# A change to a kernel

A Trainium2 kernel in raw Bass. Each change is traced through the code before it is run; then its result is given, and at the end why.

## The inputs

From the reference program:

~~~python
kernel_name = 'mk_prb_d2_jaxref_r8_c8ced8'
~~~

The reference program's inputs, by name, type and shape:

~~~text
L0_attn_x: float32 [2, 512, 256]
L0_attn_Wq: float32 [256, 128]
L0_attn_Wk: float32 [256, 128]
L0_attn_Wkg1: float32 [256, 16]
L0_attn_Wkg2: float32 [16, 128]
L0_attn_bkg2: float32 [128]
L0_attn_Wv: float32 [256, 256]
L0_attn_Wg: float32 [256, 256]
L0_attn_bg: float32 [256]
L0_attn_Wo: float32 [256, 256]
L0_attn_ln1_w: float32 [256]
L0_attn_ln2_w: float32 [256]
L0_attn_W1: float32 [256, 704]
L0_attn_W3: float32 [256, 704]
L0_attn_W2: float32 [704, 256]
L0_ffn_w_gate_up: float32 [2048, 256]
L0_ffn_w_proj: float32 [256, 1024]
L1_attn_w_qkv: float32 [256, 768]
L1_attn_b_qkv: float32 [768]
L1_attn_w_out: float32 [256, 256]
L1_attn_b_out: float32 [256]
L1_ffn_Wq: float32 [256, 256]
L1_ffn_Wk: float32 [256, 256]
L1_ffn_Wv: float32 [256, 256]
L1_ffn_Wo: float32 [256, 256]
L1_ffn_w_ln1: float32 [256]
L1_ffn_w_ln2: float32 [256]
L1_ffn_Wr: float32 [8, 256]
L1_ffn_Wg: float32 [8, 512, 256]
L1_ffn_Wu: float32 [8, 512, 256]
L1_ffn_Wd: float32 [8, 256, 512]
~~~

## The kernel

This version passes the check below. Parts that the changes do not touch are left out, as marked.

~~~python
import math
import numpy as np
import concourse.bass as bass
from concourse import mybir
from concourse.alu_op_type import AluOpType as ALU
F32 = mybir.dt.float32
F32R = mybir.dt.float32r
BF16 = mybir.dt.bfloat16
I32 = mybir.dt.int32
U32 = mybir.dt.uint32
ACT = mybir.ActivationFunctionType
AX = mybir.AxisListType
# ... lines 13 to 15 left out
CH = 512
NC = 2
TPC = CH // P
NT = NC * TPC
# ... lines 20 to 26 left out
NE = 8
# ... lines 28 to 38 left out
def jobs():
    out, at = [], 0
    for name, n in SEGMENTS:
        for c in range(0, n, STG):
            m = min(STG, n - c)
            out.append((name, c, m, at + c))
# ... lines 45 to 48 left out
BLOCKS = 2 * NC * CH // P + NE - 1
ROW = D + 2
EW = 3072
NYS = 4
EARLY = 3
XGA = 11
XG_PARTS = [(0, NC * CH // P), (NC * CH // P, NC * CH // P + XGA), (NC * CH // P + XGA, BLOCKS)]
ROUTE = [("tri", P), ("ones", P), ("carry", NE * NT), ("blocks", BLOCKS), ("ln2", D)]
CONST = [("ident", P), ("sel", 8 * P), ("selt", 15 * H), ("rope", TPC * 8), ("iota", 8), ("one", 2), ("mask", P)]
class Tally:
    def __init__(self, sem, order):
        self.sem, self.order, self.n = sem, order, 0
    def tick(self, key):
        self.n += 1
        known = self.order.setdefault(key, self.n)
        assert known == self.n, (key, known, self.n)
        return self.sem, 1
    def upto(self, key):
        return self.sem, self.order.get(key, 1)
def build(nc, orders, w_pack, t_pack, c_pack, r_pack, e_pack, vec_pack, bias_pack, x_in, out):
    from contextlib import ExitStack
    ctx = ExitStack()
    with ctx:
        tallies = {}
        def tally(name):
            tallies[name] = Tally(ctx.enter_context(nc.semaphore(name)), orders.setdefault(name, {}))
            return tallies[name]
        def sem(name):
            return ctx.enter_context(nc.semaphore(name))
        cursor = [(nc.sbuf_base + 31) // 32 * 32]
        limit = nc.sbuf_usable_end
        def at(name, shape, dt, offset):
            return nc.alloc_sbuf_tensor_at(name, [P, *shape], dt, offset=offset)
        def size(shape, dt):
            n = math.prod(shape) * (2 if dt == BF16 else 4)
            return (n + 31) // 32 * 32
        def sb(name, shape, dt):
            o = cursor[0]
            cursor[0] = o + size(shape, dt)
            assert cursor[0] <= limit, (name, cursor[0], limit)
            return at(name, shape, dt, o)
        ident = sb("ident", [P], F32)
        rope = sb("rope", [TPC, 8], F32)
        iota8 = sb("iota8", [8], F32)
        one = sb("one", [2], F32)
        maskf = sb("maskf", [P], F32)
        identb = sb("identb", [P], BF16)
        maskb = sb("maskb", [P], BF16)
        vec = sb("vec", [16], F32)
        bias = sb("bias", [1280], F32)
        X = sb("X", [NT, D], F32)
        rows = sb("rows", [NT, ROW], F32)
        XN = rows[:, :, 0:D]
        xa_at = cursor[0]
        XA = sb("XA", [NT, D], F32)
        xt_at = cursor[0]
        XTh = sb("XTh", [KC, NC * CH], F32R)
        XTl = sb("XTl", [KC, NC * CH], F32R)
        x1_at = cursor[0]
        X1h = sb("X1h", [KC, NC * CH], F32R)
        X1l = sb("X1l", [KC, NC * CH], F32R)
        NSTG = 3
        stg = sb("stg", [NSTG, STG], F32)
        mlp_at = cursor[0]
        sg = sb("sg", [2, CH], F32)
        hm = sb("hm", [3, CH], F32)
        ah = sb("ah", [3, CH], F32R)
        al = sb("al", [3, CH], F32R)
        st6 = sb("st6", [TPC, 6], F32)
        mv = sb("mv", [TPC, 2], F32)
        small = sb("small", [12, 64], F32)
        m8 = sb("m8", [TPC, 8], F32)
        i8 = sb("i8", [TPC, 8], U32)
        region = cursor[0]
        def plan(items, start):
            o, made = start, {}
            for name, shape, dt in items:
                made[name] = at(name, shape, dt, o)
# ... lines 127 to 133 stand in the diff
        m1, _ = plan([("w1h", [2, SWH], F32R), ("w1l", [2, SWH], F32R), ("w3h", [2, SWH], F32R),
                      ("w3l", [2, SWH], F32R)], ffw_at)
        qka_at = o
        m2, o = plan([("QT", [NC * CH], F32), ("KT", [NC * CH], F32), ("AT", [NC * CH], F32)], o)
        m3, _ = plan([("w2h", [6, D], F32R), ("w2l", [6, D], F32R)], qka_at)
        names0 = []
        for n, c in (("kg1", 256), ("q", 256), ("k", 256), ("v", 512), ("kg2", 128), ("g", 512), ("o", 512)):
            names0 += [(n + "h", [c], F32R), (n + "l", [c], F32R)]
        proj_w_at = o
        o_w_at = proj_w_at + 15 * 1024
        m4, o = plan(names0 + [("sel", [8, P], F32R), ("selt", [15 * H], F32), ("KGh", [CH], F32R), ("KGl", [CH], F32R),
                      ("sq", [1, CH], F32), ("acc", [2, CH], F32)], o)
        m5, o1 = plan([("OT", [2, CH], F32), ("otok", [TPC, D], F32), ("cen", [TPC, D], F32)], proj_w_at)
        assert o1 <= o_w_at
        m6, o2 = plan([("wf", [2, CH], F32), ("wb", [CH], BF16), ("ab", [2, CH], BF16), ("sgn", [2, CH], BF16),
                       ("ms", [2, CH], BF16), ("wq", [2, CH], BF16)], o)
        L0 = {**r0, **m0, **m1, **m2, **m3, **m4, **m5, **m6}
        slot_at = [region + 50176, region]
        stacks = []
        for s in range(2):
            q, o = plan([(f"Qs{s}", [H, CH], BF16), (f"Ks{s}", [H, CH], BF16)], slot_at[s])
            stacks.append((q[f"Qs{s}"], q[f"Ks{s}"]))
        qkv_w, _ = plan([("qkv0h", [2 * 768], F32R), ("qkv0l", [2 * 768], F32R), ("qkv1h", [2 * 768], F32R),
                         ("qkv1l", [2 * 768], F32R)], slot_at[1])
        l1, o = plan([("Va0", [NT, H, 17], F32), ("Va1", [NT, H, 17], F32)], region + 32768)
        o = slot_at[0] + 32768
        l1b, o1 = plan([("PTb", [4, 1280], F32), ("lgT", [CH], F32), ("lgs", [TPC, 8], F32),
                        ("Osb", [CH], F32), ("mtok", [TPC, 12], BF16), ("mT", [2, CH], BF16),
                        ("route", [sum(n for _, n in ROUTE)], F32), ("blank", [D], F32), ("choice", [NT, 2], F32),
                        ("share", [2, NT], F32), ("hot", [2, NE, NT], F32), ("both", [NE * NT], F32),
                        ("upto", [NE * NT], F32), ("before", [NE * NT], F32), ("place", [2, NE, NT], F32),
                        ("counts", [4, NE], F32), ("within", [BLOCKS, NE], F32), ("slot", [2, NT], F32), ("slot_i", [2, NT], U32)], o)
        l1a, _ = plan([("P3", [2, 3, 4, CH], BF16)], o)
        l1c, o2 = plan([("qkt", [3, CH], F32), ("rr", [2, CH], F32), ("rt", [2, 4, 4, 8], F32), ("P3c", [4, CH], BF16)], mlp_at)
        p3x, _ = plan([("P3x", [2, 4, CH], BF16)], xa_at)
        wo_w, _ = plan([("wo0h", [512], F32R), ("wo0l", [512], F32R), ("wo1h", [512], F32R), ("wo1l", [512], F32R),
                        ("wrh", [256], F32R), ("wrl", [256], F32R)], x1_at)
        pta, o = plan([("PTa", [4, 1280], F32)], mlp_at)
        l1d, o = plan([("spare", [BLOCKS, 2], F32), ("ranks", [6, NE], F32), ("by_rank", [NE, NE], F32), ("load_i", [NE], I32),
                       ("places", [2, BLOCKS], F32), ("place_i", [BLOCKS], I32), ("ones_row", [CH], BF16)], o)
        assert o <= mlp_at + 22528
        moe, _ = plan([("wall", [NE * EW], F32)], region + 4608)
        m, _ = plan([("xga", [XGA, ROW], F32)], region + 103424)
        moe.update(m)
        m, o = plan([("bsg", [2, EI], F32), ("bhm", [2, EI], F32), ("hT", [2, EI], F32), ("xh", [2, KC, P], F32R),
                      ("xl", [2, KC, P], F32R)], mlp_at)
        assert o <= mlp_at + 20480
        moe.update(m)
        m, o = plan([("wh", [2, 2, KC, EI], F32R), ("wl", [2, 2, KC, EI], F32R), ("xgc", [BLOCKS - XGA - NT, ROW], F32)], xt_at)
        assert o <= mlp_at
        moe.update(m)
        m, _ = plan([("yt", [2, NT, D], F32)], region + 4608)
        moe.update(m)
        m, _ = plan([("ys", [NYS, D], F32)], xa_at)
        moe.update(m)
        wall = moe["wall"]
        def block_rows_of(i):
            if i < NT:
                return rows[:, i, :]
            if i < XGA + NT:
                return moe["xga"][:, i - NT, :]
            return moe["xgc"][:, i - XGA - NT, :]
        L1 = {**l1, **p3x, **l1a, **l1b, **l1c, **l1d, **pta}
        CONSTS = 16 * (len(CONST) + 2)
        Wh, Wl = {}, {}
        for n in ("kg1", "q", "k", "v", "g", "kg2", "o"):
            Wh[n], Wl[n] = L0[n + "h"], L0[n + "l"]
        for n in ("w1", "w3", "w2"):
            Wh[n], Wl[n] = L0[n + "h"], L0[n + "l"]
# ... lines 203 to 211 left out
        banks = [ctx.enter_context(nc.psum_tensor(f"bank{i}", [P, CH], F32)) for i in range(8)]
# ... lines 213 to 217 left out
        s_stg = [sem(f"stage{i}_loaded") for i in range(NSTG)]
# ... lines 219 to 242 left out
        sgl = tally("silu_g_ready")
        t_abs = tally("ternary_abs")
        t_done = tally("ternary_weights")
        t_put = tally("ternary_stored")
        t_sgn = tally("ternary_signed")
        ug = tally("gla_update")
        sc = tally("gla_state")
        qs = tally("gla_readout")
        red = tally("gla_reduced")
        ot_copied = tally("gla_out_copied")
        g_sq = tally("group_squares")
        sgr = tally("gate_silu")
        hmr = tally("hidden_ready")
        ahr = tally("hidden_high")
        alr = tally("hidden_low")
        sqr = tally("hidden_square")
        accr = tally("square_sum")
        accr2 = tally("square_sum_dve")
        y = tally("mlp_out")
        ydone = tally("mlp_out_taken")
        tok = tally("token_rows")
        qk_act = tally("qk_rows_copied")
        rotated = tally("qk_rotated")
        p_h = tally("part_high")
        p_r = tally("part_rest")
        p_m = tally("part_mid")
        p_l = tally("part_low")
        v_ready = tally("v_rows")
        ones_set = tally("v_ones")
        mx = tally("row_max")
        mxp = tally("row_max_parts")
        mT_ready = tally("row_max_rows")
        ex = tally("probabilities")
        pv = tally("attention_sums")
        o_sb = tally("attention_copied")
        xbias = tally("out_bias_added")
        x_sum = tally("residual_summed")
        gate_e = tally("router_exp")
        setup = tally("constants_cast")
        blank_set = tally("blank_row_set")
        mixed = tally("choices_marked")
        placed = tally("slots_ready")
        share_set = tally("row_shares_set")
        wsh = tally("block_weights_high")
        wsl = tally("block_weights_low")
        bxh = tally("block_rows_high")
        bxl = tally("block_rows_low")
        bgate = tally("block_gate")
        bhid = tally("block_hidden")
        bht = tally("block_hidden_turned")
        by = tally("block_result")
        summed = tally("output_summed")
        units = [("ff", c) for c in range(NC)] + [("sw", c) for c in range(NC)]
        steps, first = [], {}
        for u in units:
            first[u] = len(steps)
            n = FF_STEPS if u[0] == "ff" else 6
            steps += [(u, m, n) for m in range(n)]
        def steps_of(u):
            return [s for s in range(len(steps)) if steps[s][0] == u]
        FF = [s for c in range(NC) for s in steps_of(("ff", c))]
        SWS = [s for c in range(NC) for s in steps_of(("sw", c))]
        LAG = 2
        PN = [0, 2, 1, 3]
        def branch(n):
            return 1 - n // 2, n % 2
        def tile(u):
            a, c = branch(PN[u // TPC])
            return a, c, c * TPC + u % TPC
        PIECES = [0, 4, 8, 10, 1, 5, 2, 6, 9, 11, 3, 7]
        N_GLA = NC * H
        ff_slot = {4 + int(1.5 * s): s for s in FF}
        later = {11: [("ot", 0, 0)], 19: [("ot", 0, 1)], 35: [("ot", 1, 1)]}
        GN = [("otok", 0, 0), ("otok", 0, 1), ("gn", 0, 0), ("gn", 0, 1), ("gn", 0, 2), ("got", 0, 0), ("got", 0, 1),
              ("wo", 0, 0), ("wo", 0, 1), ("rms", 0, 0), ("xat", 0, 0), ("xat", 0, 1)]
        for x, at_ in zip(GN, [20, 21, 22, 25, 25, 26, 27, 28, 29, 31, 33, 34]):
            later.setdefault(at_, []).append(x)
        later.setdefault(27, []).append(("ot", 1, 0))
        def pieces_at(slot):
            return [(f"tern{stage}", PIECES[slot - stage]) for stage in (2, 1, 0) if 0 <= slot - stage < len(PIECES)]
        def pool_finishes(i):
            return i < 6
        def pool_sums(s):
            return s < 4
        def early(slot):
            return [("ternA", PIECES[slot])] + pieces_at(slot)
        T_AHEAD = 4
        ORDER = [("norm", 0, 0), ("norm", 0, 1), ("tr", 0), ("norm", 1, 0), ("norm", 1, 1), ("cast",), ("proj", 0), ("tr", 1),
                 ("z", 0)] + early(0) + [("e1", 0), ("proj", 1), ("sp", 0)] + early(1)
        ORDER += [("z", 1)] + early(2) + [("e1", 1)]
        for q_ in range(3, T_AHEAD):
            ORDER += early(q_)
        later[0] = [("sp", 1)]
        for c in range(NC):
            for pr in range(2):
                later[2 + 2 * c + pr] = [("silug", c, pr)]
        last_in = later_w = None
# ... lines 340 to 354 stand in the diff
                ORDER.append(("in", last_in))
                if last_in >= LAG:
                    ORDER.append(("out", last_in - LAG))
                    if (last_in - LAG) % FF_STEPS == FF_STEPS - 1:
                        ORDER.append(("ss", (last_in - LAG) // FF_STEPS))
            if i - 1 in ff_slot and ff_slot[i - 1] == FF[-1]:
                ORDER += [("out", s) for s in FF[-LAG:]] + [("ss", NC - 1)]
                later_w = i + 1
            if later_w is not None:
                for k_ in (2 * (i - later_w), 2 * (i - later_w) + 1):
                    if 0 <= k_ < 6:
                        ORDER.append(("w", ("w1", "w3")[k_ // 3], k_ % 3))
            ORDER += later.get(i, [])
        W2 = [("w", "w2", k) for k in range(3)]
        ORDER += W2[:1]
        TAIL = [[("otok", 1, 0)], [("otok", 1, 1)], [("gn", 1, 0)], [("gn", 1, 1)], [("gn", 1, 2)], [("got", 1, 0)], [("got", 1, 1)],
                [("wo", 1, 0)], [("wo", 1, 1)], [("rms", 1, 0)], [("xat", 1, 0)], [("xat", 1, 1)],
                [("ln", 0, 1)], [("l1", 0, "x1", 0), ("l1", 0, "x1", 1)]]
        TAIL_AT = [0, 0, 0, 2, 4, 4, 4, 4, 4, 4, 5, 5, 9, 10]
        for i, s in enumerate(SWS):
            ORDER.append(("in", s))
            if i >= 1:
                ORDER.append(("hm", SWS[i - 1]))
            for x, at_ in zip(TAIL, TAIL_AT):
                if at_ == i:
                    ORDER += x
            if i == 0:
                ORDER += W2[1:]
            if i >= LAG:
                ORDER.append(("out", SWS[i - LAG]))
            if i == 8:
                ORDER += [("swout", 0), ("ln", 0, 0)]
            ORDER += [("qkvw", i)]
        ORDER += [("hm", SWS[-1])] + [("l1", 0, "xt", 0), ("l1", 0, "xt", 1)] + [("out", s) for s in SWS[-LAG:]]
        NORM_1 = [("ln", 1, 0), ("ln", 1, 1), ("l1", 1, "x1", 0), ("l1", 1, "x1", 1), ("l1", 1, "xt", 0), ("l1", 1, "xt", 1)]
        beside = {}
        for x, at_ in zip(NORM_1, [1, 3, 5, 5, 6, 7]):
            beside.setdefault(at_, []).append(x)
        N_TILES = 2 * NT
        ORDER += [("xb", 0), ("ones", 0), ("swout", 1)]
        for u in range(N_TILES + 3):
            if u < N_TILES:
                ORDER.append(("qk", u))
            if 0 <= u - 2 < N_TILES:
                ORDER.append(("feat", u - 2))
            if 0 <= u - 3 < N_TILES:
                ORDER.append(("mid", u - 3))
            ORDER += beside.get(u, [])
        ORDER += [("xb", 1), ("w", "wo1"), ("w", "wr"), ("w", "wo0")]
        ST_LAG = 8
        N_HEADS = 4 * H
        QUADS = N_HEADS // 4
        CHAIN_AT = [0, 1, 2, 3, 4, 5, 6, 7, 8, 9, 10, 12, 12, 13]
        after = {}
        for n in range(4):
            a, c = branch(n)
            at0 = H * n + 21
            chain = [("at", n, 0), ("at", n, 1), ("wout", n, 0), ("wout", n, 1)]
            if a == 1:
                chain += [("xm", c, 0), ("xm", c, 1), ("xm", c, 2), ("xm", c, 3), ("mt", c, 0), ("mt", c, 1), ("lg", c),
                          ("lgt", c), ("rt", c, 0), ("rt", c, 1)]
            for x, at_ in zip(chain, CHAIN_AT):
                after.setdefault(at0 + at_, []).append(x)
        for x, at_ in (("rank",), H + 35), (("place",), H + 36), (("put", 0), H + 37), (("put", 1), H + 39):
            after.setdefault(at_, []).append(x)
        stack_at = {}
        for n in range(1, 4):
            for half in range(2):
                for j in range(3):
                    g = (6 * half + 2 * j) if n == 1 else H * (n - 1) + 8 * half + 2 * j
                    stack_at[g] = ("stk", n, half, j, g)
        for g in range(N_HEADS + ST_LAG):
            h_ = g - ST_LAG
            quad_end = g % 4 == 0 and 0 < g <= N_HEADS
            if quad_end:
                ORDER.append(("mxp", g // 4 - 1))
            if g < N_HEADS:
                ORDER.append(("s", g))
# ... lines 433 to 435 left out
            if h_ >= 0:
                ORDER.append(("st", h_))
            if quad_end:
                ORDER.append(("mxq", g // 4 - 1))
            if g in stack_at:
                ORDER.append(stack_at[g])
            if h_ % 4 == 1 and h_ > 8:
                ORDER.append(("ott", h_ // 4 - 2))
# ... lines 444 to 447 left out
        for i in range(BLOCKS):
            if i + 1 < BLOCKS:
                ORDER += [("bx", i + 1), ("bw", i + 1, 0)]
            ORDER.append(("gu", i))
            if i + 1 < BLOCKS:
                ORDER.append(("bw", i + 1, 1))
            if i >= 1:
                ORDER.append(("dn", i - 1))
            ORDER.append(("ht", i))
        ORDER.append(("dn", BLOCKS - 1))
# ... lines 458 to 462 left out
        def part_rows(at_, part):
            if at_ == 2:
                return L1["P3c"][:] if part == 2 else L1["P3x"][:, part]
            return L1["P3"][:, at_ % 3 % 2, part]
# ... lines 467 to 488 left out
        def _(sp):
            sp.dma_start(X[:, 0:TPC, :], x_in[0].rearrange("(t p) d -> p t d", p=P)).then_inc(s_x[0], 16)
            o = 0
            for (name, n), t in zip(CONST, (ident, L0["wf"], L0["selt"], rope, iota8, one, maskf)):
# ... lines 493 to 520 left out
            def write_pieces(at_):
                sp.wait_ge(*p_l.upto(4 * at_ + 3))
                for pc in range(3):
                    sp.dma_start(pieces[PN[at_], :, pc].rearrange("b p t -> p b t"), part_rows(at_, pc))\
                        .then_inc(s_pw[PN[at_]], 16)
# ... lines 526 to 559 left out
            def expert_weights(k):
# ... lines 561 to 566 left out
                at_ = (k + EARLY) % NE * EW
                sp.dma_start(wall[:, at_:at_ + EW], e_pack[bass.ds(e0, P), :]).then_inc(s_wb[k], 16)
# ... lines 569 to 588 left out
            for h in range(NT // 2):
                for j in range(2):
                    r0 = (j * NT + 2 * h) * P
                    sp.dma_start(moe["yt"][:, j, 2 * h:2 * h + 2, :], results[r0:r0 + 2 * P, :].rearrange("(t p) d -> p t d", p=P))\
# ... lines 593 to 600 left out
        def _(pe):
            held = {}
            place_of = []
            def read_place(i):
                place_of.append(pe.value_load(L1["place_i"][0:1, i:i + 1], min_val=0, max_val=(NE - 1) * EW))
            def claim(b, who, key):
                if b in held:
                    pe.wait_ge(*held[b][0].upto(held[b][1]))
                held[b] = (who, key)
# ... lines 610 to 637 left out
            def rows_to_features(c):
                for v, src in (("x1", XA), ("xt", XN)):
                    pe.wait_ge(*xn_ready.upto((0, c, v)))
                    for k in range(KC):
                        b = (v == "x1") * 2 + k
                        key = (v, 0, c, k)
                        claim(b, lo, key)
                        transposes(b, lambda t: src[:, c * TPC + t, k * P:(k + 1) * P]).then_inc(*mm.tick(key))
            def project(c):
                for k in range(KC):
                    pe.wait_ge(*lo.upto(("x1", 0, c, k)))
                for b, (w, n, col, who, key) in enumerate([
# ... lines 650 to 652 left out
                    claim(b, who, key)
                    feature(b, w, n, col, P, X1h, X1l, c).then_inc(*mm.tick(key))
                wait_w("g")
                for pr in range(2):
                    claim(5 + pr, dproj, ("g", c, pr))
# ... lines 658 to 661 left out
                pe.wait_ge(*lo.upto(("kg", 0, c)))
                claim(7, dproj, ("z", c))
                product(banks[7][:], [(Wh["kg2"][:], L0["KGh"][:]), (Wh["kg2"][:], L0["KGl"][:]),
                                      (Wl["kg2"][:], L0["KGh"][:])]).then_inc(*mm.tick(("z", c)))
            def to_products(p):
                pe.wait_ge(*t_sgn.upto(p))
                pe.wait_ge(*setup.upto("identb"))
                claim(3, t_put, p)
                bb = banks[3][:].bitcast(BF16)
                for q in range(4):
                    last = nc.tensor.transpose(bb[:, q * P:(q + 1) * P], L0["wq"][:, PIECES.index(p) % 2, q * P:(q + 1) * P],
                                               identb[:])
                last.then_inc(*mm.tick(("tern", p)))
            def mlp_in(s, gb, ub):
                (kind, c), m, n = steps[s]
                for b, gate, who in ((gb, True, sgr), (ub, False, hmr)):
                    claim(b, who, s)
                    key = ("gate" if gate else "up", s)
                    cs = slice(c * CH, (c + 1) * CH)
                    if kind == "ff":
                        if c == 0:
                            pe.wait_ge(*t_put.upto(m // 2 + (0 if gate else 4)))
                        col = (0 if gate else 1024) + m * P
                        terms = [(L0["wgu"][:, k, col:col + P], x[:, k, cs]) for k in range(KC) for x in (XTh, XTl)]
                        product(banks[b][:], terms).then_inc(*mm.tick(key))
                    else:
                        feature(b, "w1" if gate else "w3", SWH, SWO[m], SW[m], X1h, X1l, c).then_inc(*mm.tick(key))
            def mlp_out(s, yb):
                u, m, n = steps[s]
                kind, c = u
                pe.wait_ge(*alr.upto(s))
                if m == 0:
                    claim(yb, ydone, (u, 1))
                    claim(yb + 1, ydone, (u, 3))
                r = s % 3
                M = SW[m] if kind == "sw" else P
                if kind == "ff":
                    wh, wl = L0["wpr"][:, m, :], None
                    if c == 0:
                        for rt in range(2):
                            pe.wait_ge(*t_put.upto(8 + 2 * rt + m // 4))
                else:
                    wh, wl = Wh["w2"][0:M, m, :], Wl["w2"][0:M, m, :]
                for t in range(TPC):
                    a_h, a_l = ah[0:M, r, t * P:(t + 1) * P], al[0:M, r, t * P:(t + 1) * P]
                    terms = [(a_h, wh), (a_l, wh)] + ([(a_h, wl)] if wl is not None else [])
                    last = product(banks[yb + t // 2][:, t % 2 * D:(t % 2 + 1) * D], terms,
                                   start=m == 0 and t % 2 == 0, stop=m == n - 1, skip_group_check=True)
                last.then_inc(*y.tick(s))
            def square_sums(c):
                pe.wait_ge(*accr2.upto(FF_STEPS * (c + 1) - 1))
                claim(4, dproj, ("ss", c))
                for t in range(TPC):
                    last = nc.tensor.matmul(banks[4][:, t:t + 1], L0["acc"][:, c, t * P:(t + 1) * P], one[:, 0:1],
                                            start=t == 0, stop=True, skip_group_check=True)
                last.then_inc(*mm.tick(("ss", c)))
            def to_tokens(c, pr):
                pe.wait_ge(*ot_copied.upto((c, 1)))
                b = spare(c, pr)
                claim(b, dproj, ("otok", c, pr))
                for i in range(2):
                    t = 2 * pr + i
                    for k in range(2):
                        last = nc.tensor.transpose(banks[b][:, i * D + k * P:i * D + (k + 1) * P],
                                                   L0["OT"][:, k, t * P:(t + 1) * P], ident[:])
                last.then_inc(*mm.tick(("otok", c, pr)))
            def replicate(i):
                c, d = i // H, i % H
# ... lines 730 to 736 stand in the diff
            def reduce(i):
                pe.wait_ge(*qs.upto(i))
                c, d = i // H, i % H
                half, dd = d // 8, d % 8
                if dd == 0:
                    claim(2, ot_copied, (c, half))
                o = (7 - dd) * H
                nc.tensor.matmul(banks[2][:], L0["selt"][:, o:o + P], L0["QS"][:, i % 2, :],
                                 start=dd == 0, stop=dd == 7).then_inc(*red.tick(i))
            def split_rows(v, c, k, src, b):
                pe.wait_ge(*tok.upto((v, c)))
                key = (v, 0, c, k)
                claim(b, lo, key)
                transposes(b, lambda t: src[:, t, k * P:(k + 1) * P]).then_inc(*mm.tick(key))
            def qk_project(u):
                a, c, t = tile(u)
                xh, xl = ((XTh, XTl), (X1h, X1l))[a]
                wait_w(f"qkv{a}")
                if u % TPC == 0:
                    for k in range(KC):
                        pe.wait_ge(*lo.upto((("xt", "x1")[a], 1, c, k)))
                claim(u % 2, dproj if a == 0 else qk_act, ("qkt", u))
                token(banks[u % 2][:], f"qkv{a}", 768, 0, 512, xh, xl, t).then_inc(*mm.tick(("qk", u)))
                b = 6 + u // 2 % 2
                if u % 2 == 0:
                    claim(b, v_ready, u // 2)
                last = token(banks[b][:, u % 2 * D:(u % 2 + 1) * D], f"qkv{a}", 768, 512, D, xh, xl, t)
                if u % 2 == 1:
                    last.then_inc(*mm.tick(("v", u // 2)))
            def to_feature(u):
                pe.wait_ge(*(rotated if tile(u)[0] == 0 else qk_act).upto(("qkt", u)))
                b = 4 + u % 2
                claim(b, p_r, u)
                transposes(b, lambda q: L1["qkt"][:, u % 3, q * P:(q + 1) * P]).then_inc(*mm.tick(("qkT", u)))
            S_GROUPS = [(2, (1,)), (1, (0, 2)), (0, (3,))]
            T_GROUPS = [(3, (0,)), (4, (1, 3)), (5, (2,))]
            def scores(g):
                n, h = g // H, g % H
                if h % 8 == 0:
                    pe.wait_ge(s_stack[n % 2][h // 8], 9 * 16 * (n // 2 + 1))
                Q, K = stacks[n % 2]
                for i_, (b, tiles) in enumerate(S_GROUPS):
                    claim(b, mx, (g, i_))
                    o = 0
                    for i in tiles:
                        w = (i + 1) * P
                        nc.tensor.matmul(banks[b][:, o:o + w], Q[0:96, h, i * P:(i + 1) * P], K[0:96, h, 0:w],
                                         start=True, stop=False)
                        last = nc.tensor.matmul(banks[b][:, o + w - P:o + w], identb[:], maskb[:], start=False, stop=True)
                        o += w
                    last.then_inc(*mm.tick(("s", g, i_)))
            def maxima_rows(q):
                pe.wait_ge(*mxp.upto(q))
                claim(7, mT_ready, q)
                bb = banks[7][:].bitcast(BF16)
                for t in range(TPC):
                    last = nc.tensor.transpose(bb[0:12, t * P:(t + 1) * P], L1["mtok"][:, t, :], identb[:])
                last.then_inc(*mm.tick(("mT", q)))
            def scores_t(g):
                n, h = g // H, g % H
                if h == 0:
                    pe.wait_ge(s_ones[n % 2], 16)
                if h % 4 == 0:
                    pe.wait_ge(s_mrow[g // 4 % 2], 48 * (g // 8 + 1))
                Q, K = stacks[n % 2]
                for i_, (b, tiles) in enumerate(T_GROUPS):
                    claim(b, ex, (g, i_))
                    o = 0
# ... lines 805 to 812 left out
            def attend(q, j):
                n = q // 4
                a, c = branch(n)
                if j == 0:
# ... lines 817 to 822 left out
                    claim(6, o_sb, q)
# ... lines 824 to 832 left out
            def attend_rows(q):
                pe.wait_ge(*o_sb.upto(q))
                claim(7, tok, ("att", q))
                transposes(7, lambda t: L1["Osb"][:, t * P:(t + 1) * P]).then_inc(*mm.tick(("ott", q)))
            def block_transposes(i):
                pe.wait_ge(s_xg[rows_part(i)], 16)
                claim(6, bxl, i)
# ... lines 840 to 842 left out
            def block_in(i):
                xh, xl = moe["xh"][:, i % 2], moe["xl"][:, i % 2]
                pe.wait_ge(*bxl.upto(i))
                for half, who in ((0, bgate), (1, bhid)):
                    b = 2 * half + i % 2
                    claim(b, who, i)
# ... lines 849 to 854 left out
            def block_turn(i):
                pe.wait_ge(*bhid.upto(i))
                claim(4, bht, i)
                transposes(4, lambda t: moe["bhm"][:, i % 2, t * P:(t + 1) * P]).then_inc(*mm.tick(("ht", i)))
            def block_out(i):
                pe.wait_ge(*bht.upto(i))
                b = 5 + 2 * (i % 2)
                claim(b, by, i)
# ... lines 863 to 867 left out
            for it in ORDER:
# ... lines 869 to 873 left out
                elif op == "rep":
# ... lines 875 to 877 left out
                elif op == "red":
# ... lines 879 to 899 left out
                elif op == "wo":
# ... lines 901 to 905 left out
                    claim(b, dproj, ("wo", c, pr))
# ... lines 907 to 909 left out
                elif op == "l1":
# ... lines 911 to 913 left out
                    claim(b, lo, (v, 1, c, k))
# ... lines 915 to 930 left out
                elif op == "at":
                    _, n, k = it
                    pe.wait_ge(*tok.upto(("att", 4 * n + 3)))
                    claim(side(n == 3, k), lo, ("at", n, k))
                    transposes(side(n == 3, k), lambda t: XA[:, branch(n)[1] * TPC + t, k * P:(k + 1) * P]).then_inc(*mm.tick(("at", n, k)))
                elif op == "wout":
# ... lines 937 to 946 left out
                    claim(b, dproj, ("wout", n, pr))
# ... lines 948 to 950 left out
                elif op == "mt":
                    _, c, k = it
                    pe.wait_ge(*tok.upto(("xm", c)))
                    claim(7, lo, ("mt", 1, c, k))
                    transposes(7, lambda t: XN[:, c * TPC + t, k * P:(k + 1) * P]).then_inc(*mm.tick(("mt", 1, c, k)))
                elif op == "lg":
# ... lines 957 to 960 left out
                    claim(7, proj, ("lg", c))
                    feature(7, "wr", P, 0, P, XTh, XTl, c).then_inc(*mm.tick(("lg", c)))
                elif op == "lgt":
                    c = it[1]
                    pe.wait_ge(*proj.upto(("lg", c)))
                    claim(7, dproj, ("lgt", c))
                    transposes(7, lambda t: L1["lgT"][:, t * P:(t + 1) * P]).then_inc(*mm.tick(("lgt", c)))
                elif op == "rank":
                    pe.wait_ge(s_route, 16)
                    pe.wait_ge(*mixed.upto("before"))
                    claim(7, placed, "rank")
                    nc.tensor.matmul(banks[7][:, 0:NE * NT], tri, L1["both"][:], start=True, stop=False, skip_group_check=True)
                    nc.tensor.matmul(banks[7][:, 0:NE * NT], ones_m, L1["before"][:], start=False, stop=True,
                                     skip_group_check=True)
# ... lines 975 to 988 left out
        def _(act):
# ... lines 990 to 1001 left out
            def project(c):
# ... lines 1003 to 1008 left out
                high(L0["VTh"][:, 0, cs], 3, ("v", 0, c, 0))
                high(L0["VTh"][:, 1, cs], 4, ("v", 0, c, 1))
# ... lines 1011 to 1048 left out
            def part_high(u):
                at_ = u // TPC
                act.wait_ge(*mm.upto(("qkT", u)))
                if u % TPC == 0 and at_ == 2:
                    for k in range(KC):
                        act.wait_ge(*mm.upto(("x1", 1, 1, k)))
                if u % TPC == 0 and at_ == 3:
# ... lines 1056 to 1080 left out
            for it in ORDER:
# ... lines 1082 to 1098 left out
                elif op == "sp":
                    c = it[1]
                    act.wait_ge(*dproj.upto(("sp", c)))
                    nc.scalar.activation(L0["AT"][:, c * CH:(c + 1) * CH], hm[:, 1, :], ACT.Exp, scale=-1.0 / 16)\
# ... lines 1103 to 1116 left out
                elif op == "ot":
                    _, c, half = it
                    act.wait_ge(*red.upto(c * H + 8 * half + 7))
# ... lines 1120 to 1203 left out
        def _(dve):
# ... lines 1205 to 1256 left out
            def project(c):
# ... lines 1258 to 1260 left out
                nc.vector.tensor_scalar(L0["KT"][:, cs], banks[2][:], HD ** -0.5, None, ALU.mult).then_inc(*dproj.tick(("k", c)))
                low(L0["VTl"][:, 0, cs], 3, L0["VTh"][:, 0, cs], ("v", 0, c, 0))
                low(L0["VTl"][:, 1, cs], 4, L0["VTh"][:, 1, cs], ("v", 0, c, 1))
            def gate_rows(c, pr):
                dve.wait_ge(*mm.upto(("g", c, pr)))
                t0 = c * TPC + 2 * pr
                nc.vector.tensor_tensor(XA[:, t0:t0 + 2, :], banks[5 + pr][:].rearrange("p (t d) -> p t d", t=2),
                                        bias[:, 0:D].unsqueeze(1).broadcast_to([P, 2, D]), ALU.add)\
                    .then_inc(*dproj.tick(("g", c, pr)))
            G = CH // 64
            def quantize(p):
                i = PIECES.index(p)
                scl, half, thr = small[:, 5, 0:G // 2].bitcast(BF16), small[:, 7, 0:G // 2].bitcast(BF16), small[:, 6, 0:G]
                ab, ms = L0["ab"][:, i % 2, :], L0["ms"][:, i % 2, :]
                g3 = lambda t: t.rearrange("p (g n) -> p g n", n=64)
                spread = lambda t: t.unsqueeze(2).broadcast_to([P, G, 64])
                dve.wait_ge(*t_abs.upto((p, 0)))
                link(nc.vector.tensor_reduce(thr, g3(ab), AX.X, ALU.add))
                tell(nc.vector.tensor_scalar(scl, thr, 1.0 / 64, 1e-8, ALU.mult, ALU.max))
                link(nc.vector.tensor_scalar(half, thr, 1.0 / 128, 0.5e-8, ALU.mult, ALU.max))
                if i >= 2:
                    dve.wait_ge(*t_sgn.upto(PIECES[i - 2]))
                link(nc.vector.tensor_tensor(g3(ms), g3(ab), spread(half), ALU.is_gt))
                if pool_finishes(i):
                    nc.vector.tensor_tensor(g3(ms), g3(ms), spread(scl), ALU.mult).then_inc(*t_done.tick(p))
                else:
                    link(nc.vector.tensor_tensor(g3(ms), g3(ms), spread(scl), ALU.mult))
                    link(nc.vector.tensor_tensor(ms, ms, ab, ALU.subtract))
                    nc.vector.tensor_tensor(ms, ab, ms, ALU.add).then_inc(*t_done.tick(p))
                dve.wait_ge(*t_done.upto(p))
            def mlp(s, ub):
                (kind, c), m, n = steps[s]
                M = SW[m] if kind == "sw" else P
                dve.wait_ge(*mm.upto(("up", s)))
                dve.wait_ge(*sgr.upto(s))
                if s == 0:
                    dve.wait_ge(*decay.upto(("a", NC - 1)))
                if s >= 3:
                    dve.wait_ge(*alr.upto(s - 3))
                    if steps[s - 3][0][0] == "ff":
                        dve.wait_ge(*sqr.upto(s - 3))
                nc.vector.tensor_tensor(hm[0:M, s % 3, :], sg[0:M, s % 2, :], banks[ub][0:M, :], ALU.mult).then_inc(*hmr.tick(s))
            def sum_squares(s):
                if s not in FF or pool_sums(s) or s in squares_summed:
                    return
                squares_summed.add(s)
                c = steps[s][0][1]
                dve.wait_ge(*sqr.upto(s))
                if steps[s][1] == 0:
                    ins = nc.vector.tensor_copy(L0["acc"][:, c, :], L0["sq"][:, 0, :])
                else:
                    dve.wait_ge(*(accr if pool_sums(s - 1) else accr2).upto(s - 1))
                    ins = nc.vector.tensor_tensor(L0["acc"][:, c, :], L0["acc"][:, c, :], L0["sq"][:, 0, :], ALU.add)
                ins.then_inc(*accr2.tick(s))
            squares_summed = set()
            def ff_out(c):
                u = ("ff", c)
                dve.wait_ge(*mm.upto(("ss", c)))
                v, r = small[:, 0, 0:TPC], small[:, 1, 0:TPC]
                nc.vector.tensor_scalar(v, banks[4][:, 0:TPC], 1.0 / 1024, EPS_F32, ALU.mult, ALU.add).then_inc(*dproj.tick(("ss", c)))
                dve.wait_ge(*dproj.upto(("ss", c)))
                rsqrt(r, v, TPC, 4)
                for t in range(TPC):
                    g = c * TPC + t
                    nc.vector.scalar_tensor_tensor(X[:, g, :], banks[6 + t // 2][:, t % 2 * D:(t % 2 + 1) * D], r[:, t:t + 1],
                                                   X[:, g, :], ALU.mult, ALU.add).then_inc(*ydone.tick((u, t)))
            def gla_update(i):
                c = i // H
                dve.wait_ge(*mm.upto(("rep", i)))
# ... lines 1330 to 1345 stand in the diff
                nc.vector.tensor_copy(L0["otok"][:, 2 * pr:2 * pr + 2, :].rearrange("p t d -> p (t d)"),
                                      banks[spare(c, pr)][:]).then_inc(*dproj.tick(("otok", c, pr)))
            def group_norm(c, stage):
                sm, mn, vr, rs_ = (small[:, i, :] for i in (0, 1, 2, 8))
                byh = lambda t: t[:].rearrange("p t (d h) -> p t h d", h=H)
                nat = lambda t: t[:].rearrange("p t (d h) -> p t d h", h=H)
                wide = lambda s_: s_.rearrange("p (t h) -> p t h", h=H).unsqueeze(2).broadcast_to([P, TPC, HD, H])
                if stage == 0:
                    for pr in range(2):
                        dve.wait_ge(*dproj.upto(("otok", c, pr)))
                    if c == 1:
                        for k in range(KC):
                            dve.wait_ge(*mm.upto(("xat", 0, 0, k)))
                    link(nc.vector.tensor_reduce(sm.rearrange("p (t h) -> p t h", h=H), byh(L0["otok"]), AX.X, ALU.add))
                    link(nc.vector.tensor_scalar(mn, sm, 1.0 / HD, None, ALU.mult))
                    nc.vector.tensor_tensor(nat(L0["cen"]), nat(L0["otok"]), wide(mn), ALU.subtract)\
                        .then_inc(*tok.tick(("cen", c)))
                    dve.wait_ge(*tok.upto(("cen", c)))
                elif stage == 1:
                    dve.wait_ge(*g_sq.upto(c))
                    link(nc.vector.tensor_reduce(sm.rearrange("p (t h) -> p t h", h=H), byh(L0["otok"]), AX.X, ALU.add))
                    link(nc.vector.tensor_scalar(vr, sm, 1.0 / HD, EPS, ALU.mult, ALU.add))
                    rsqrt(rs_, vr, 64, 4)
                else:
                    link(nc.vector.tensor_tensor(nat(L0["cen"]), nat(L0["cen"]), wide(rs_), ALU.mult))
                    for pr in range(2):
                        dve.wait_ge(*sgl.upto((c, pr)))
                    nc.vector.tensor_tensor(L0["cen"][:], L0["cen"][:], XA[:, c * TPC:(c + 1) * TPC, :], ALU.mult)\
                        .then_inc(*tok.tick(("got", c)))
            def rms_factors(half):
                v, r = small[:, 0, 0:TPC], small[:, 1, 0:TPC]
                if half == 1:
                    link(nc.vector.tensor_tensor(v, mv[:, :, 0], mv[:, :, 0], ALU.mult))
                    link(nc.vector.scalar_tensor_tensor(v, v, EPS, mv[:, :, 1], ALU.add, ALU.add))
                    rsqrt_guess(r, v, TPC, 4)
                    newton(r, v, TPC, 4, 1)
                else:
                    newton(r, v, TPC, 4, 2)
            def rms_scale(c, dst, key):
                r = small[:, 1, 0:TPC]
                for t in range(TPC):
                    ins = nc.vector.tensor_scalar(dst[:, t, :], XA[:, c * TPC + t, :], r[:, t:t + 1], None, ALU.mult)
                    if t < TPC - 1:
                        tell(ins)
                ins.then_inc(*tok.tick((key, c)))
            def ln2_rows(c):
                r = small[:, 1, 0:TPC]
                dve.wait_ge(s_route, 16)
                for t in range(TPC):
                    g = c * TPC + t
                    ins = nc.vector.scalar_tensor_tensor(XN[:, g, :], XA[:, g, :], r[:, t:t + 1], ln2_row,
                                                         ALU.mult, ALU.mult)
                    if t < TPC - 1:
                        tell(ins)
                ins.then_inc(*tok.tick(("xm", c)))
            def rms_rows(c, dst, key):
                stats(XA, c)
                rms_factors(1)
                rms_factors(2)
                rms_scale(c, dst, key)
            def sw_out(c):
                u = ("sw", c)
                for pr in range(2):
                    dve.wait_ge(*y.upto(steps_of(u)[-1]))
                    t0 = c * TPC + 2 * pr
                    link(nc.vector.tensor_tensor(XA[:, t0:t0 + 2, :], banks[6 + pr][:].rearrange("p (t d) -> p t d", t=2),
                                                 XA[:, t0:t0 + 2, :], ALU.add))
                    for i in range(2):
                        nc.vector.tensor_tensor(X[:, t0 + i, :], X[:, t0 + i, :], XA[:, t0 + i, :], ALU.add)\
# ... lines 1415 to 1526 left out
                nc.vector.tensor_tensor(before, upto_, both, ALU.subtract).then_inc(*mixed.tick("before"))
# ... lines 1528 to 1566 left out
            for it in ORDER:
                op = it[0]
                if op == "norm":
                    _, c, stage = it
                    if stage == 0:
                        dve.wait_ge(s_x[c], 16)
                    (norm_stats if stage == 0 else norm_rows)(0, c)
# ... lines 1574 to 1606 left out
                elif op == "scan":
                    gla_scan(it[1])
                elif op == "upd":
# ... lines 1610 to 1734 left out
        def _(pool):
# ... lines 1736 to 1778 left out
            def read_out(i):
                c = i // H
                pool.wait_ge(*sc.upto(i))
                if i >= 2:
                    pool.wait_ge(*red.upto(i - 2))
                if i % H == 0:
                    pool.wait_ge(*proj.upto(("q", c)))
                nc.gpsimd.tensor_tensor(L0["QS"][:, i % 2, :], L0["QT"][:, c * CH:(c + 1) * CH], L0["S"][:, i % 2, :],
# ... lines 1787 to 1799 left out
            for it in ORDER:
# ... lines 1801 to 1803 left out
                elif op == "read":
# ... lines 1805 to 1807 left out
                elif op == "w":
                    if it[1] == "w2":
                        pool.wait_ge(*red.upto(N_GLA - 1))
# ... lines 1811 to 1934 left out
def kernel(**inputs):
# ... lines 1936 to 1942 left out
    def program(orders):
# ... lines 1944 to 1946 left out
        o = nc.dram_tensor("out", [NC, CH, D], F32, kind="ExternalOutput").ap()
# ... lines 1948 to 1954 left out
~~~

## The check

Each version is built for the chip and then run in the instruction-level simulator with its race detector on. The run must end, and the outputs must be finite and agree with the reference within bounds. A version can fail by a data race, a semaphore race, a deadlock, NaN or inf, wrong values, a read of memory that it has not written, or a refusal by the build. The simulator fills memory that was never written with NaN and refuses most reads of bytes that still belong to an earlier tile.

## Change 1, to the kernel above

~~~diff
--- before.py
+++ after.py
@@ -127,7 +127,7 @@
                 o += size(shape, dt)
                 assert o <= limit, (name, o, limit)
             return made, o
-        r0, o = plan([("VTh", [2, NC * CH], F32R), ("VTl", [2, NC * CH], F32R), ("U", [3, CH], F32),
+        r0, o = plan([("VTh", [2, NC * CH], F32R), ("VTl", [2, NC * CH], F32R),
                       ("S", [2, CH], F32), ("QS", [2, CH], F32)], region)
         ffw_at = o
         m0, o = plan([("wgu", [KC, 2048], F32R), ("wpr", [8, D], F32R)], o)
@@ -340,15 +340,15 @@
         for i in range(N_GLA + 4):
             p = pieces_at(i + T_AHEAD)
             ORDER += [("ternA", x[1]) for x in p if x[0] == "tern0"]
-            for op, stage in (("scan", 2), ("read", 3), ("rep", 0), ("upd", 1)):
+            for op, stage in (("rep", 0), ("upd", 1), ("scan", 1), ("read", 2)):
                 if 0 <= i - stage < N_GLA:
                     ORDER.append((op, i - stage))
             if last_in is not None:
                 ORDER.append(("hm", last_in))
                 last_in = None
             ORDER += [x for x in p if x[0] == "tern1"]
-            if 0 <= i - 4 < N_GLA:
-                ORDER.append(("red", i - 4))
+            if 0 <= i - 3 < N_GLA:
+                ORDER.append(("red", i - 3))
             ORDER += [x for x in p if x[0] != "tern1"]
             if i in ff_slot:
                 last_in = ff_slot[i]
@@ -730,7 +730,7 @@
                 if d == 0:
                     for h2 in range(2):
                         pe.wait_ge(*lo.upto(("v", 0, c, h2)))
-                claim(d % 2, ug, i)
+                claim(d % 2, sc, i)
                 cs = slice(c * CH, (c + 1) * CH)
                 product(banks[d % 2][:], [(L0["sel"][:, d % 8, :], L0["VTh"][:, d // 8, cs]),
                                           (L0["sel"][:, d % 8, :], L0["VTl"][:, d // 8, cs])]).then_inc(*mm.tick(("rep", i)))
@@ -1330,16 +1330,14 @@
                 if i % H == 0:
                     dve.wait_ge(*decay.upto(("a", c)))
                     dve.wait_ge(*dproj.upto(("k", c)))
-                if i >= 3:
-                    dve.wait_ge(*sc.upto(i - 3))
-                nc.vector.tensor_tensor(L0["U"][:, i % 3, :], L0["KT"][:, c * CH:(c + 1) * CH], banks[i % 2][:], ALU.mult)\
+                nc.vector.tensor_tensor(banks[i % 2][:], L0["KT"][:, c * CH:(c + 1) * CH], banks[i % 2][:], ALU.mult)\
                     .then_inc(*ug.tick(i))
             def gla_scan(i):
                 c = i // H
                 dve.wait_ge(*ug.upto(i))
                 if i >= 2:
                     dve.wait_ge(*qs.upto(i - 2))
-                nc.vector.tensor_tensor_scan(L0["S"][:, i % 2, :], L0["AT"][:, c * CH:(c + 1) * CH], L0["U"][:, i % 3, :], 0.0,
+                nc.vector.tensor_tensor_scan(L0["S"][:, i % 2, :], L0["AT"][:, c * CH:(c + 1) * CH], banks[i % 2][:], 0.0,
                                              ALU.mult, ALU.add).then_inc(*sc.tick(i))
             def rows_in(c, pr):
                 dve.wait_ge(*mm.upto(("otok", c, pr)))
~~~

### Trace

**Step 1. The hunks.**
- Plan: `("U", [3, CH], F32)` leaves `r0`, so `ffw_at` and everything planned after it drop by 3·512·4 = 6144 bytes.
- ORDER: the tuple becomes rep(i), upd(i-1), scan(i-1), read(i-2); `red` moves from i-4 to i-3. `later` and `ff_slot` are untouched.
- PE `replicate`: `claim(d % 2, sc, i)` replaces `ug`; banks 0 and 1.
- DVE `gla_update`: writes `banks[i % 2]` in place; the `sc.upto(i - 3)` wait goes.
- DVE `gla_scan`: reads `banks[i % 2]` in place of `U`.

**Step 2. Does the shifted layout overlay something live?** Offsets from `region`: VTh 0–8192, VTl –16384, S –20480, QS –24576, so `ffw_at` = 24576. `qkv_w` at `slot_at[1]` = region takes 4·1536·4 = 24576 bytes. It ends exactly where `w1h` begins, so the live SwiGLU weights are not touched. It now covers QS and all of S, formerly U and S[0]. The last reader of QS is reduce(31). The `qkvw` ops come after `("w","w2",0)`, where Pool holds `pool.wait_ge(*red.upto(N_GLA - 1))`, and after `("otok",1,0)`, whose PE part waits on `ot_copied` of chunk 1, while Act's `ot` waits on `red`. The qkvw handler is left out, but each of those engines has already met red(31) by then.

**Step 3. Does w2 collide with Va1?** m0 is 24576 bytes, so `qka_at` = 49152. `Va0` and `Va1` run from 32768 to 50176, so the last 1024 bytes of Va1 fall on `w2h[:, 0, :]`. That row is read last by `mlp_out` with m = 0, whose last trip is SWS[6], put out at i = 8. Later SwiGLU inputs are still issued on PE at i = 11, and matmuls complete in program order by the Trainium skill's TensorE page. Va1 already lay over the w3 weights, which that last input reads. The wait of `ones` is left out; any wait that protects those weights covers this row as well.

**Step 4. Are the new operands legal?** The update has one PSUM input (`banks`) and one SBUF input (KT), with an fp32 PSUM output. The scan has AT in SBUF and one PSUM input. The Trainium skill's PSUM page allows VectorE one PSUM tensor input and 4-byte writes. Legal.

**Step 5. Are banks 0 and 1 ordered?** rep(i) writes; upd(i) waits `mm` rep(i) and increments `ug`; scan(i) waits `ug.upto(i)`; rep(i+2) claims the bank and waits sc(i). At i = 0, 1, 2: rep(2) waits sc(0), issued by DVE in slot 1. S slots: scan(i) waits qs(i-2). QS slots: read(i) waits red(i-2). Removing the U wait takes away only a protection of U. This chain is ordered and has no cycle of its own.

**Step 6. What else depends on the slot in which `red` runs?** `reduce` has, at dd == 0, `claim(2, ot_copied, (c, half))`. So the first reduce of each half waits for the previous half's `ot`.
- Old: red(7) in slot 11, `ot(0,0)` in `later[11]`, red(8) in slot 12. The copy stood before the claim that needs it.
- New: red(7) in slot 10, red(8) in slot 11, `ot(0,0)` still in `later[11]`, which is appended at the end of slot 11.

So PE now meets the wait on `ot_copied (0,0)` before `ot(0,0)` stands in ORDER. Different engines can still run past this, if Act reaches `ot(0,0)` without needing any later PE work.

**Step 7. What stands between red(8) and ot(0,0) in slot 11?** `ff_slot = {4 + int(1.5 * s): s}`: s = 0, 1, 2, 3, 4, 5 gives 4, 5, 7, 8, 10, 11. Slot 11 therefore holds `("in", 5)`, appended after `red` and before `later`. Its PE part is `mlp_in(5)`, which ticks `("gate", 5)` after red(8) on PE's queue.

`claim(b, who, s)` frees the gate bank by `sgr`, the tally "gate_silu", and `sg` has two slots, so the gate's activation is made from that bank. The Act handler for `in` is in left-out lines. If Act does its silu at `in`, the cycle is:
- PE in red(8) waits `ot_copied (0,0)`;
- Act stands in silu(5), ahead of `ot(0,0)`, waiting for `mm ("gate", 5)`;
- that matmul stands behind red(8) on PE.

PE's semaphore wait blocks its stream. The Trainium skill's TensorE page lets only weight loads be pulled ahead, not matmuls.

**Step 8. Could silu run at `hm` instead?** `hm(5)` would come in slot 12, and Act would then reach `ot(0,0)` freely. `hm` is where DVE multiplies `sg` by the up bank after `sgr.upto(s)`, one slot after `in`; that lag makes sense with the activation placed at `in`. The printed lines do not show it outright, so the other boundaries are tested too.

**Step 9. The other half boundaries.**
- red(16) is now in slot 19, with `ot(0,1)` in `later[19]`. s = 10 gives 4 + 15 = 19, so `in(10)` lies between them: the same shape.
- red(24) is now in slot 27. `later[27]` is `("got", 0, 0)` from GN first, then `ot(1,0)`, which is appended afterwards. PE's transposes for `got` follow red(24). `split_rows` claims its bank with `lo`, so the high and low halves are taken from that bank; if Act takes the high half, it again waits on PE before `ot(1,0)`.
- red(31) is in slot 34 and `ot(1,1)` in slot 35: no claim follows within the loop, so this closes.

Three boundaries out of three have an item between the claim and its release that needs PE work behind the claim.

**Step 10. Is there another way out of the claim?** `held[2]` is set by the previous reduce to (`ot_copied`, (0, 0)), and `claim` issues the wait unconditionally. Act's printed `ot` waits only on `red.upto(c * H + 8 * half + 7)`, which red(7) meets; what holds it back is its place in Act's in-order stream. Nothing else printed frees bank 2.

**Step 11. Weighing.** The layout and the in-place PSUM work close; the riskiest of these, the bank rewrite, closes by `claim(d % 2, sc, i)`. The `red` shift without a matching `ot` shift makes PE and Act wait on each other at slot 11, before any wrong output could be stored. The one reservation is the unseen Act handler for `in`. The forecast is a deadlock.

Verdict before the run: it deadlocks (chance of passing: 10 in 100).

### Result

The version deadlocked.

~~~text
DeadlockException: Deadlock detected!
simulate(): machine quiescent with 11 timeline(s) still parked — deadlock:
  Core 0: PE waits for ACT, ACT waits for PE.
  Core 0: PE is stuck at I-1035 (Matmult, kernel.py:744): gla_out_copied (Sem164) is 0 and must be >= 1. ACT I-6225 (TensorCopy, kernel.py:1122) would add 1, but comes 2 instructions after I-6222, where ACT is stuck; 3 more instructions would add to it.
  Core 0: ACT is stuck at I-6222 (EventSemaphore, just before kernel.py:1037): products_done (Sem147) is 58 and must be >= 59. PE I-1041 (Matmult, kernel.py:617) would add 1, but comes 5 instructions after I-1035, where PE is stuck; 687 more instructions would add to it.
  Core 0: SP is stuck at I-235 (DMACopy, kernel.py:504): weights_split (Sem148) is 7 and must be >= 8. PL I-10855 (TensorTensor, kernel.py:1741) would add 1, but comes 46 instructions after I-10779, where PL is stuck; 17 more instructions would add to it.
  Core 0: PL is stuck at I-10779 (TensorTensor, kernel.py:1784): gla_reduced (Sem163) is 8 and must be >= 9. PE I-1035 (Matmult, kernel.py:744) would add 1, but PE is stuck at it; 23 more instructions would add to it.
  Core 0: DVE is stuck at I-8199 (EventSemaphore, just before kernel.py:1302): products_done (Sem147) is 58 and must be >= 60. PE I-1041 (Matmult, kernel.py:617) would add 1, but com
~~~

## Trying a fix

Step 6 found it, with step 7's cycle: PE's I-1035 is red(8), waiting for gla_out_copied 0 to reach 1; ACT's I-6222 waits for products_done 59, at 58, two instructions before the copy I-6225. Step 9's slots 19 and 27 need the same shift.

~~~diff
--- before.py
+++ after.py
@@ -313,10 +313,10 @@
         N_GLA = NC * H
         ff_slot = {4 + int(1.5 * s): s for s in FF}
-        later = {11: [("ot", 0, 0)], 19: [("ot", 0, 1)], 35: [("ot", 1, 1)]}
+        later = {10: [("ot", 0, 0)], 18: [("ot", 0, 1)], 35: [("ot", 1, 1)]}
         GN = [("otok", 0, 0), ("otok", 0, 1), ("gn", 0, 0), ("gn", 0, 1), ("gn", 0, 2), ("got", 0, 0), ("got", 0, 1),
               ("wo", 0, 0), ("wo", 0, 1), ("rms", 0, 0), ("xat", 0, 0), ("xat", 0, 1)]
         for x, at_ in zip(GN, [20, 21, 22, 25, 25, 26, 27, 28, 29, 31, 33, 34]):
             later.setdefault(at_, []).append(x)
-        later.setdefault(27, []).append(("ot", 1, 0))
+        later.setdefault(26, []).append(("ot", 1, 0))
         def pieces_at(slot):
             return [(f"tern{stage}", PIECES[slot - stage]) for stage in (2, 1, 0) if 0 <= slot - stage < len(PIECES)]
~~~

red(7), red(15) and red(23) now stand in slots 10, 18 and 26, each followed by its copy, and the claims of bank 2 come in slots 11, 19 and 27. The last copy has no later reduce and can stay in slot 35. No space is added. The remaining risk is an overlay among the tiles moved down by 6144 bytes, guarded in left-out lines, which the deadlock could have hidden; passing is still likelier. Chance of passing: 77 in 100.

The patched version passed the check.

The run confirms that a copy standing in the slot of its half's last reduce ends the cycle; the patched version was not run on a chip. It is a cure: it adds no wait and keeps every part of change 1. `ot(1,0)` now stands before `("got", 0, 1)`, not after it. Slots 19 and 27 were not tested alone. Another place is the ORDER loop, appending each `ot` right after its half's last `red`.

## Why change 1 failed

A claim on a bank waits for the op that empties it, so that op must be reachable on its own engine without work queued behind the claim. The rule comes from `claim`, from the order in which each engine takes its share of ORDER, and from the message.

Before the change the first reduce of a half stood one slot after the previous half's `ot`, which kept this order. A chip would be harmed too: the Trainium skill's architecture page gives each engine its own instruction stream, and its page on hangs lists unsatisfiable waits.

The trace in hindsight. Steps 6 and 7 decided it: the claim on bank 2, and the cycle through `in(5)`.

Step 9 is false at "`later[27]` is `("got", 0, 0)` from GN first": the GN list puts `("got", 0, 0)` at 26 and `("got", 0, 1)` at 27; that a `got` stands before `ot(1,0)` holds. Step 1 is too wide at "everything planned after it": the plans at fixed offsets, such as `Va0` at `region + 32768` and those at `slot_at`, do not move, as steps 2 and 3 use. Step 10 is loose at "the previous reduce": `held[2]` was set by red(0), since only dd == 0 claims the bank.

Steps 7 and 9 rested on left-out handlers. The failing run shows ACT parked on a PE tick before `ot`, so a silu at `in(5)`, which step 8 doubted, is likely. The boundaries at slots 19 and 27 were never reached with their old `ot` places, so step 9's cycles there stay likely, not shown. Step 3's "Va1 already lay over the w3 weights" rests on `SWH`, which is not printed; the patched version keeps that layout and passed.

To carry over. When an op in a shared issue order is moved, check every op that frees a bank it claims: its own engine must be able to reach and finish it without work that stands behind the claim. Placing it before the claim is the simple way. Placed after the claim it is safe only if nothing before it on its engine needs, directly or through another engine, work behind the claim.
